# A change to a kernel

A Trainium2 kernel in raw Bass. Each change is traced through the code before it is run; then its result is given, and at the end why.

## The inputs

From the reference program:

~~~python
kernel_name = 'mk_adaln_d1_jaxref_r4_9c84b6'
~~~

The reference program's inputs, by name, type and shape:

~~~text
L0_attn_X: float32 [4, 512, 512]
L0_attn_W_in: float32 [1536, 512]
L0_attn_b_in: float32 [1536]
L0_attn_W_out: float32 [512, 512]
L0_attn_b_out: float32 [512]
L0_ffn_gate_w: float32 [64, 512]
L0_ffn_gu_w: float32 [64, 256, 512]
L0_ffn_dp_w: float32 [64, 512, 128]
L0_ffn_sh_gate_w: float32 [128, 512]
L0_ffn_sh_up_w: float32 [128, 512]
L0_ffn_sh_down_w: float32 [512, 128]
L0_ffn_sh_gate1_w: float32 [1, 512]
L0_c: float32 [4, 512]
L0_wmod: float32 [512, 3072]
~~~

## The kernel

This version passes the check below. Parts that the changes do not touch are left out, as marked.

~~~python
from contextlib import ExitStack
import numpy as np
import concourse.bass as bass
from concourse import mybir
ALU = mybir.AluOpType
ACT = mybir.ActivationFunctionType
F32 = mybir.dt.float32
BF16 = mybir.dt.bfloat16
I32 = mybir.dt.int32
U32 = mybir.dt.uint32
P = 128
BATCH = 4
SEQ = 512
D = 512
KC = D // P
TPB = SEQ // P
TOKENS = BATCH * SEQ
TILES = TOKENS // P
ROT = D // 2
HALF = ROT // 2
EXPERTS = 64
TOPK = 8
INNER = 128
EV = EXPERTS + 1
GU = 2 * INNER
WROW = KC * GU + D
WSLOTS = 4
SLOT_COLS = TOKENS // P
PAIRS = TOKENS * TOPK
XW = D + EXPERTS
EXPERT_TILES = TOKENS * TOPK // P + EXPERTS
PLAN = EXPERT_TILES + 8
# ... lines 33 to 38 stand in the diff
BACK = 5
SOON = 2
FIRST_SUMS = 2 * BACK
EARLY = 2
LATE = TOPK - EARLY
BY_PE = 4
NMOD = 6
LN_EPS = 1e-5
NEG = -3.0e38
ROOT_GUESS = 1.8348545e-20
C_ID, C_TRI, C_TRI65, C_FLAT = 0, 128, 256, 256 + EV
CONSTS = C_FLAT + PLAN
PICKS = [(7, 6, 5), (4, 3), (2, 1), (0,)]
PARTS = [(1, 4), (4, 6), (6, 8), (8, 27), (27, 46), (46, EXPERTS + 1)]
PART_OF_TILE = [0, 0, 0, 1, 1, 2, 2, 5]
class Tally:
    def __init__(self, sem, start=0):
        self.sem, self.start, self.n = sem, start, 0
    def mark(self, ins):
        ins.then_inc(self.sem, 1)
        self.n += 1
        return self.start + self.n
def build(nc, x_in, w_in, b_col, b_row, w_out, b_out, gates, experts, c_t, w_mod, tables, rope_rows,
          rope_cols, out):
    slots = nc.dram_tensor("slot_table", [P * EXPERTS * SLOT_COLS, 1], I32)
    h2_rows = nc.dram_tensor("h2_rows", [TOKENS, XW], F32)
    y_rows = nc.dram_tensor("y_rows", [PAIRS, D], F32)
    h2t_kept = nc.dram_tensor("h2t_kept", [P, KC * SEQ], F32)
    mod_rows = nc.dram_tensor("mod_rows", [BATCH, NMOD * D], F32)
    ctx = ExitStack()
    with ctx:
        def sb(name, shape, dt=F32):
            return ctx.enter_context(nc.sbuf_tensor(name, shape, dt))
        def sem(name):
            return ctx.enter_context(nc.semaphore(name))
        x = sb("x", [P, TILES * D])
        front = sb("front", [P, KC * NMOD * D])
        region = [front[:, i * KC * D:(i + 1) * KC * D] for i in range(NMOD)]
        wmod = [region[i].rearrange("p (k d) -> p k d", k=KC) for i in (0, 3, 4, 1, 2, 5)]
        hT = region[0].rearrange("p (k s) -> p k s", k=KC)
        qT = region[1].rearrange("p (k s) -> p k s", k=KC)
        woa = region[2].rearrange("p (k s) -> p k s", k=KC)
        kv = region[3].rearrange("p (i d) -> p i d", i=TPB)
        kb, vb, rope_t, res_t = (region[4][:, i * D:(i + 1) * D] for i in range(4))
        rope_q = [region[5][:, D:2 * D], region[5][:, 2 * D:3 * D]]
        shared_w = sb("shared_w", [P, WROW])
# ... lines 85 to 87 left out
        wqkv = sb("wqkv", [P, KC * 3 * D])
        win = wqkv[:, :].rearrange("p (k e) -> p k e", k=KC)
        down_w = [region[5][:, 3 * D:4 * D]]
# ... lines 91 to 105 left out
        ident = const[:, C_ID:C_ID + P]
# ... lines 107 to 110 left out
        pair = sb("pair", [P, TILES, TOPK], I32)
        first_row = sb("first_row", [P, EXPERTS], I32)
# ... lines 113 to 118 left out
        mean_var = sb("mean_var", [P, TILES, 2])
        rstd = sb("rstd", [P, TILES])
        shift = sb("shift", [P, TILES])
        std = sb("std", [P, TILES])
# ... lines 123 to 130 left out
        asum = sb("asum", [P, KC])
        logit = sb("logit", [P, TPB, EV])
        topv = sb("topv", [P, TPB, TOPK])
        ntop = sb("ntop", [P, TPB])
        replaced = sb("replaced", [P, TPB, EXPERTS])
        mask = sb("mask", [P, TPB, EV], BF16)
        seen = sb("seen", [P, TPB + 1, EV], BF16)
        etop = sb("etop", [P, TPB, EXPERTS])
        wtok = sb("wtok", [P, TPB, EXPERTS])
        esum = sb("esum", [P, TPB])
        esh = sb("esh", [P, TPB])
        rsum = sb("rsum", [P, TPB])
        sh1 = sb("sh1", [P, TPB])
        gate_sh = sb("gate_sh", [P, TILES])
        rank_i = sb("rank_i", [P, TPB, EXPERTS], I32)
        rank_c = sb("rank_c", [P, TPB, EXPERTS], I32)
        key = sb("key", [P, TPB, EXPERTS])
        ktop = sb("ktop", [P, TILES, TOPK])
        spot = sb("spot", [P, TPB, TOPK], I32)
        spot_p = sb("spot_p", [P, TPB, TOPK], I32)
        spot_c = sb("spot_c", [P, TPB, TOPK], I32)
        place = [sb(f"place{i}", [P, TPB, TOPK], I32) for i in range(2)]
        arow = region[5][0:1, 0:D]
        count_f = sb("count_f", [EV, 1])
        count_i = sb("count_i", [EV, 1], I32)
        tiles_i = sb("tiles_i", [EV, 1], I32)
        tiles_f = sb("tiles_f", [EV, 1])
        col_step = sb("col_step", [EV, 1])
        cum = sb("cum", [EV, 1])
        past = sb("past", [EV, PLAN])
        plan_f = sb("plan_f", [1, 2, PLAN])
        plan = sb("plan", [1, 2, PLAN], I32)
        cum_i = sb("cum_i", [1, EV], I32)
        rounds_f = sb("rounds_f", [1, 1])
        rounds_i = sb("rounds_i", [1, 1], I32)
        xg = [front[:, i * XW:(i + 1) * XW] for i in range(ROUND)]
        gid = sb("gid", [P, ROUND], I32)
# ... lines 168 to 174 stand in the diff
        back_half = [[(wqkv if h[0] >= 20 else front)[:, (h[0] % 20) * D:(h[0] % 20 + LATE // 2) * D]
                      .rearrange("p (k d) -> p k d", k=LATE // 2) for h in halves] for halves in back_at]
        back = [[half[:, k, :] for half in halves for k in range(LATE // 2)] for halves in back_half]
        early = ([wo[:, i, :] for i in range(4)] + [xn[:, i, :] for i in range(4)] + [h2[:, i, :] for i in range(4)]
                 + [rows_a[:, i, :] for i in range(3)] + [rows_b[:, i, :] for i in range(2)] + [bias_kv[:, i, :] for i in range(2)]
                 + [r[:, 2 * i:2 * i + 2, :].rearrange("p a c -> p (a c)") for r in (kcos, ksin) for i in range(2)]
                 + [qcos[:, :], qsin[:, :], shared_act[:, :], shared_inter[:, :]]
                 + [shared_w[:, i * D:(i + 1) * D] for i in range(3)] + [region[5][:, i * D:(i + 1) * D] for i in (2, 3)])
        early = [early[k * TILES:(k + 1) * TILES] for k in range(EARLY)]
        assert all(len(e) == TILES for e in early)
        modr = [h2[0:BATCH, 0:3, :], h2T[0:BATCH, 0:3, :]]
        bout_r = h2[0:BATCH, 3, :]
        first = [h2T[0:BATCH, 3, :], shared_inter[0:BATCH, :]]
        mod_t = [shared_w[0:BATCH, i * D:(i + 1) * D] for i in range(3)]
# ... lines 189 to 194 stand in the diff
        s_wmod_part = [sem(f"s_wmod0_{k}") for k in range(KC)]
        s_wmod = [sem(f"s_wmod{i}") for i in range(NMOD)]
        s_x0 = sem("s_x0")
        s_x1 = sem("s_x1")
        s_xrest = sem("s_xrest")
        s_win = [sem("s_win_q"), sem("s_win_k"), sem("s_win_v")]
        s_att = sem("s_att")
        s_late = sem("s_late")
        s_modw = sem("s_modw")
        s_rows_a = sem("s_rows_a")
        s_rows_b = sem("s_rows_b")
        s_rows_g = sem("s_rows_g")
        s_prefill = sem("s_prefill")
        s_h2w = sem("s_h2w")
        s_kept = sem("s_kept")
        s_again = sem("s_again")
        s_scat = [sem("s_scat0"), sem("s_scat1")]
        s_scat_last = [sem(f"s_scat_last{i}") for i in range(len(PICKS))]
        s_tbl = [sem(f"s_tbl{i}") for i in range(len(PARTS))]
        s_fill = sem("s_fill")
        s_silu = sem("s_silu")
        s_mod = sem("s_mod")
        s_modv = sem("s_modv")
        s_modT = sem("s_modT")
        s_modr = sem("s_modr")
        s_first = sem("s_first")
        s_cst = sem("s_cst")
        s_v = sem("s_v")
        s_vl = sem("s_vl")
        s_va = sem("s_va")
        s_vb = sem("s_vb")
        s_vq = sem("s_vq")
        s_vc = sem("s_vc")
        s_vd = sem("s_vd")
        s_mv = sem("s_mv")
        s_xn = sem("s_xn")
        s_pres = sem("s_pres")
# ... lines 232 to 257 left out
        s_sht = sem("s_sht")
# ... lines 259 to 286 left out
        s_xT = sem("s_xT")
        s_G = sem("s_G")
        s_sl = sem("s_sl")
        s_in = sem("s_in")
        s_I = sem("s_I")
        s_iT = sem("s_iT")
        s_d = sem("s_d")
# ... lines 294 to 307 left out
        x_tiles = x[:, :].rearrange("p (g d) -> p g d", g=TILES)
# ... lines 309 to 311 left out
        def x_at(g):
            return x[:, bass.ds(g * D, D)]
# ... lines 314 to 317 left out
        FIRST_TURN = (3, 5, 6, 7)
# ... lines 319 to 325 left out
        HT = TPB // 2
# ... lines 327 to 333 left out
        def rounds_used(eng):
            return eng.value_load(rounds_i[0:1, 0:1], min_val=0, max_val=ROUNDS - 1) + 1
        block = ctx.enter_context(nc.Block())
        @block.sync
        def _(sp):
# ... lines 339 to 383 left out
            sp.dma_start(slots[:, :].rearrange("(p c) w -> p (c w)", p=P), tbl[:, 0:EXPERTS * SLOT_COLS]).then_inc(s_prefill, 16)
# ... lines 385 to 405 left out
            def load_w(e):
                slot = (e & (WSLOTS - 1)) * WROW
                sp.dma_start(wqkv[:, bass.ds(slot, WROW)], experts[bass.ds(e, 1)].rearrange("o p w -> (o p) w")).then_inc(s_w, 16)
# ... lines 409 to 433 left out
            def next_w(e):
                done = sp.value_load(cum_i[0:1, bass.ds(e - WSLOTS, 1)], min_val=1, max_val=EXPERT_TILES)
                sp.wait_ge(s_d, done)
# ... lines 437 to 440 left out
            def all_landed(e):
                tiles = sp.value_load(cum_i[0:1, e:e + 1], min_val=e, max_val=EXPERT_TILES)
# ... lines 443 to 445 left out
            def read_early(k, groups):
                all_landed(EXPERTS - (TOPK - 1 - k))
# ... lines 448 to 451 left out
            with sp.Fori(WSLOTS + 1, EXPERTS - 3) as e:
                next_w(e)
            for e in range(EXPERTS - 3, EV):
                next_w(e)
                n = e - (EXPERTS - 3)
                read_early(n // 2, range(TILES // 2 * (n % 2), TILES // 2 * (n % 2 + 1)))
            all_landed(EXPERTS - LATE // 2)
            for g in range(3):
                read_back(g, 1)
            for g in range(3, BACK):
                done = sp.value_load(cum_i[0:1, EXPERTS - BACK + g:EXPERTS - BACK + g + 1], min_val=1, max_val=EXPERT_TILES)
                sp.wait_ge(s_d, done)
# ... lines 464 to 469 left out
            sp.wait_ge(s_w, 16 * EXPERTS)
            for g in range(BACK, BACK + SOON):
                refill_second(g)
            used = rounds_used(sp)
            for landed in s_sc:
                sp.wait_ge(landed, used * (16 * ROUND // YBUFS))
# ... lines 476 to 480 left out
            for g in range(TILES):
                if g + BACK < TILES:
# ... lines 483 to 488 left out
            sp.wait_ge(s_out, 16 * TILES)
        @block.gpsimd
        def _(pool):
            pool.iota(tbl[:, :], pattern=[[0, DUMMY_COL + 1]], base=PAIRS, channel_multiplier=0).then_inc(s_fill, 1)
            pool.iota(pair[:, :, :], pattern=[[P * TOPK, TILES], [1, TOPK]], base=0, channel_multiplier=TOPK).then_inc(s_fill, 1)
            pool.iota(first_row[:, :], pattern=[[TOKENS, EXPERTS]], base=0, channel_multiplier=0).then_inc(s_fill, 1)
            def put_pair(b, i, k, done):
                pool.indirect_dma_start(
                    out=slots[:, :], out_offset=bass.IndirectOffsetOnAxis(ap=place[b % 2][:, i, k:k + 1], axis=0),
# ... lines 498 to 519 left out
            def gather(t, s):
                if not (isinstance(t, int) and t < ROUND):
# ... lines 522 to 524 left out
                pool.indirect_dma_start(
                    out=xg[s], out_offset=None, in_=h2_rows[:, :],
                    in_offset=bass.IndirectOffsetOnAxis(ap=gid[:, s:s + 1], axis=0),
                    bounds_check=TOKENS - 1, oob_is_err=False).then_inc(s_xg[s], 16)
            def put_rows(t, s):
# ... lines 530 to 532 left out
                pool.indirect_dma_start(
                    out=y_rows[:, :], out_offset=bass.IndirectOffsetOnAxis(ap=sid[:, s:s + 1], axis=0),
# ... lines 535 to 559 left out
            used = rounds_used(pool)
            with pool.Fori(1, ROUNDS) as r:
                with pool.If(r < used):
                    round_pool(r)
            for n in range(AHEAD):
                pool.wait_ge(s_xg[n], used * 16 + 16)
            for k in range(EARLY):
                pool.wait_ge(s_early[k], 16 * TILES)
            for g in range(FIRST_SUMS, TILES):
                pool.tensor_tensor(early[0][g], early[0][g], early[1][g], ALU.add).then_inc(s_pool_sum, 1)
        @block.scalar
        def _(sc):
            sc.wait_ge(s_cT, 16)
            sc.activation(silu_c[:, :], cT[:, :], ACT.Silu).then_inc(s_silu, 1)
# ... lines 574 to 653 left out
            def shared_silu(b):
# ... lines 655 to 658 left out
                sc.activation(act_of[b], bank[gate_banks[b]][:, :], ACT.Silu).then_inc(s_shs, 1)
            norm1(0)
            turned_h(0)
            key_norms(0)
            take_q(0, range(0, 3))
            norm1(1)
            take_q(0, range(3, KC))
            turned_h(1)
            for b in range(BATCH):
                if b + 1 < BATCH:
                    norm2(b)
                    key_norms(b + 1, range(0, 1))
                    turned_h2(b, range(0, 2))
                    key_norms(b + 1, range(1, 2))
                    turned_h2(b, range(2, KC))
                    exponents(b)
                    key_norms(b + 1, range(2, TPB))
                    take_q(b + 1, range(0, 3))
                    if b + 2 < BATCH:
                        norm1(b + 2)
                    take_q(b + 1, range(3, KC))
                else:
                    norm2_half(b, 0)
                    turned_h2_half(b, 0)
                    norm2_half(b, 1)
                    turned_h2_half(b, 1)
                    exponents(b)
                if b + 2 < BATCH:
                    turned_h(b + 2, range(0, 2))
                if b == 0:
                    shared_silu(0)
                if b + 2 < BATCH:
                    turned_h(b + 2, range(2, KC))
            for b in range(1, BATCH):
                shared_silu(b)
            def take_x(t, s):
                sc.wait_ge(s_T, t + 1)
                if not (isinstance(t, int) and t < 4):
                    sc.wait_ge(s_G, t - 3)
# ... lines 698 to 706 stand in the diff
                    sc.wait_ge(s_in, t - ROUND + 1)
                    sc.wait_ge(s_sc[s % YBUFS], 16 * (ROUND // YBUFS) * r + 16 * (s // YBUFS - 1))
                e = ((col >> (SLOT_COLS.bit_length() - 1)) + (EXPERTS - 1)) & (EXPERTS - 1)
                sc.activation(wgt[:, s:s + 1], xg[s][:, bass.ds(e + D, 1)], ACT.Copy).then_inc(s_wgt, 1)
# ... lines 711 to 717 stand in the diff
                        sc.wait_ge(s_tbl[PART_OF_TILE[s]], 16)
                    else:
                        for i in range(3, len(PARTS)):
# ... lines 721 to 728 stand in the diff
            with sc.Fori(1, ROUNDS) as r:
                with sc.If(r < used):
                    round_act(r)
        @block.vector
        def _(ve):
            def step(t, ins):
                ve.wait_ge(t.sem, t.mark(ins))
            t0 = Tally(s_v)
            ve.memset(ones_bf[:, :], 1.0).then_inc(s_cst, 1)
            ve.memset(ones1[:, :], 1.0).then_inc(s_cst, 1)
            ve.memset(mask[:, :, 0:1], 1.0).then_inc(s_cst, 1)
            ve.memset(seen[:, TPB, :], 0.0).then_inc(s_cst, 1)
            def one_over_root(t, n, to, last, cols=slice(0, TPB)):
                step(t, ve.tensor_scalar(to.bitcast(I32), var[:, n, cols].bitcast(I32), 1, 0x7fffffff,
                                         ALU.logical_shift_right, ALU.bitwise_xor))
                step(t, ve.tensor_scalar(to, to, ROOT_GUESS, None, ALU.mult))
                for i in range(3):
                    step(t, ve.scalar_tensor_tensor(out=corr[:, n, cols], in0=to, scalar=-0.5, in1=to, op0=ALU.mult, op1=ALU.mult))
                    step(t, ve.tensor_tensor(corr[:, n, cols], corr[:, n, cols], var[:, n, cols], ALU.mult))
                    done = ve.scalar_tensor_tensor(out=to, in0=corr[:, n, cols], scalar=1.5, in1=to, op0=ALU.add, op1=ALU.mult)
                    if last is None or i < 2:
                        step(t, done)
                    else:
                        done.then_inc(last, 1)
            def stats1(b):
                t = Tally(s_vl, (2 * TPB + 13) * b)
                at = slice(b * TPB, (b + 1) * TPB)
                if b:
                    ve.wait_ge(s_mv, b)
                for i in range(TPB):
                    a = t.mark(ve.bn_stats(stats[:, i, :], x_at(b * TPB + i)))
                for i in range(TPB):
                    ve.wait_ge(s_vl, a - TPB + 1 + i)
                    apart(ve)
                    c = t.mark(ve.bn_aggr(mean_var[:, b * TPB + i, :], stats[:, i, :]))
                ve.wait_ge(s_vl, c)
                step(t, ve.tensor_scalar(var[:, 0, :], mean_var[:, at, 1], LN_EPS, None, ALU.add))
# ... lines 766 to 875 left out
            def places(b):
# ... lines 877 to 882 left out
                step(t, ve.tensor_tensor(rank_c[:, :, :], rank_i[:, :, :],
                                         first_row[:, :].unsqueeze(1).to_broadcast([P, TPB, EXPERTS]), ALU.bitwise_or))
# ... lines 885 to 894 left out
            def weights(b):
# ... lines 896 to 905 left out
                ve.tensor_tensor(wtok[:, :, :], wtok[:, :, :], rsum[:, :].unsqueeze(2).to_broadcast([P, TPB, EXPERTS]),
# ... lines 907 to 956 left out
            def places_half(b, j, t):
# ... lines 958 to 965 left out
                step(t, ve.tensor_tensor(rank_c[:, at, :], rank_i[:, at, :],
                                         first_row[:, :].unsqueeze(1).to_broadcast([P, HT, EXPERTS]), ALU.bitwise_or))
# ... lines 968 to 1002 left out
            def scale_down(b):
                ve.wait_ge(s_rows_g, 16 * BATCH)
                ve.wait_ge(s_shw, 16)
                ve.tensor_tensor(down_w[b], shared_w[:, KC * GU:WROW], rows_g[:, b, :], ALU.mult).then_inc(s_dw, 1)
            def shared_sum(b, tiles=range(TPB)):
                for i in tiles:
                    g = b * TPB + i
                    ve.wait_ge(s_shd, g + 1)
                    ve.scalar_tensor_tensor(out=x_at(g), in0=bank[down_banks[b][i]][:, :], scalar=gate_sh[:, g:g + 1],
                                            in1=x_at(g), op0=ALU.mult, op1=ALU.add).then_inc(s_sht, 1)
            def tokens(t, n):
                col = ve.value_load(plan[0:1, 0, bass.ds(t, 1)], min_val=0, max_val=DUMMY_COL)
                if not (isinstance(t, int) and t < ROUND):
                    ve.wait_ge(s_T, t - ROUND + 1)
                ve.tensor_scalar(gid[:, n:n + 1], tbl[:, bass.ds(col, 1)], TOPK.bit_length() - 1, None,
# ... lines 1018 to 1039 left out
            for b in range(BATCH):
# ... lines 1041 to 1066 left out
                else:
# ... lines 1068 to 1078 left out
                        choose_half(b, j, tc)
                        places_half(b, j, td)
                    finish_h2(ve, b)
                    weights(b)
                    ve.wait_ge(s_cnt, 1)
                    step(t0, ve.tensor_copy(count_i[:, :], bank[6][0:EV, 0:1]))
                    step(t0, ve.tensor_scalar(count_f[:, :], count_i[:, :], float(P - 1), None, ALU.add))
                    step(t0, ve.tensor_copy(count_i[:, :], count_f[:, :]))
                    step(t0, ve.tensor_scalar(tiles_i[:, :], count_i[:, :], 7, None, ALU.logical_shift_right))
                    step(t0, ve.tensor_copy(tiles_f[:, :], tiles_i[:, :]))
                    step(t0, ve.tensor_scalar(tiles_f[:, :], tiles_f[:, :], 1.0, None, ALU.max))
                    step(t0, ve.memset(tiles_f[0:1, :], 0.0))
                    step(t0, ve.tensor_scalar(col_step[:, :], tiles_f[:, :], -1.0, float(SLOT_COLS), ALU.mult, ALU.add))
                    ve.tensor_copy(tiles_f[:, :], tiles_f[:, :]).then_inc(s_ntile, 1)
                    ve.wait_ge(s_cum, 1)
                    step(t0, ve.tensor_copy(cum[:, :], bank[6][0:EV, 1:2]))
                    t0.mark(ve.tensor_copy(cum_i[:, :], bank[6][0:1, 8:8 + EV]))
                    step(t0, ve.tensor_scalar(rounds_f[:, :], bank[6][0:1, 8 + EV - 1:8 + EV], -1.0, None, ALU.add))
                    step(t0, ve.tensor_copy(rounds_i[:, :], rounds_f[:, :]))
                    step(t0, ve.tensor_scalar(rounds_i[:, :], rounds_i[:, :], ROUND.bit_length() - 1, None, ALU.logical_shift_right))
                    ve.tensor_scalar(past[:, :], const[0:EV, C_FLAT:C_FLAT + PLAN], cum[:, 0:1], None, ALU.is_ge).then_inc(s_past, 1)
                    shared_inner(KEPT)
                    ve.wait_ge(s_flat, 1)
                    t0.mark(ve.tensor_tensor(plan_f[:, 0, :], bank[7][0:1, 0:PLAN], const[0:1, C_FLAT:C_FLAT + PLAN], ALU.add))
                    step(t0, ve.tensor_scalar(plan_f[:, 1, :], bank[7][0:1, 256:256 + PLAN], float(EV - 1), None, ALU.min))
                    step(t0, ve.tensor_scalar(plan_f[:, 0, :], plan_f[:, 0, :], float(DUMMY_COL), None, ALU.min))
                    ve.tensor_copy(plan[:, 0, :], plan_f[:, 0, :]).then_inc(s_plan, 1)
                    ve.tensor_copy(plan[:, 1, :], plan_f[:, 1, :]).then_inc(s_plan, 1)
                    ve.wait_ge(s_plan, 2)
                    first_tokens(range(0, 3))
                    shared_inner(HELD)
                    shared_sum(KEPT)
                    first_tokens(range(3, 5))
                    shared_inner(LAST)
                    shared_sum(HELD)
                    shared_sum(LAST)
                    ve.wait_ge(s_sht, TILES)
# ... lines 1116 to 1125 stand in the diff
                if not (isinstance(t, int) and t < YBUFS):
                    ve.wait_ge(s_sc[s % YBUFS], 16 * (ROUND // YBUFS) * r + 16 * (s // YBUFS))
# ... lines 1128 to 1136 stand in the diff
                    if n < AHEAD:
                        first_tokens([n])
                    else:
                        if n == AHEAD:
                            for i in range(3, len(PARTS)):
                                ve.wait_ge(s_tbl[i], 16)
                        tokens(n, n % ROUND)
            def round_ve(r):
                for s in range(ROUND):
                    t = r * ROUND + s
                    if isinstance(r, int):
# ... lines 1148 to 1166 stand in the diff
                ve.wait_ge(s_fl[g % BACK][1], 16 * (g // BACK + 1))
                step(tf, ve.tensor_tensor(part[4], part[4], part[5], ALU.add))
                ve.tensor_tensor(into[g], into[g], part[4], ALU.add).then_inc(s_pre, 1)
            def early_pair(g):
                ve.tensor_tensor(early[0][g], early[0][g], early[1][g], ALU.add).then_inc(s_esum, 1)
            for k in range(EARLY):
                ve.wait_ge(s_early[k], 16 * TILES)
            for g in range(BACK):
                late_pair(g, early[1])
            ve.wait_ge(s_pre, BACK)
            for g in range(FIRST_SUMS):
                early_pair(g)
            for g in range(TILES):
                if g < FIRST_SUMS:
                    ve.wait_ge(s_esum, g + 1)
                else:
                    ve.wait_ge(s_pool_sum, g - FIRST_SUMS + 1)
                if g >= BACK:
                    late_pair(g, early[0])
                    ve.wait_ge(s_pre, g + 1)
                ve.wait_ge(s_ft, g + 1)
                step(tf, ve.tensor_tensor(early[0][g], early[0][g], sum_bank[g % BACK][:, :], ALU.add))
                step(tf, ve.tensor_tensor(early[0][g], early[0][g], rows_g[:, g // TPB, :], ALU.mult))
                ve.tensor_tensor(x_at(g), x_at(g), early[0][g], ALU.add).then_inc(s_fo, 1)
        @block.tensor
        def _(pe):
            pe.wait_ge(s_silu, 1)
            def modulate(m):
                if m:
                    pe.wait_ge(s_wmod[m], 16)
                for k in range(KC):
                    if m == 0:
                        pe.wait_ge(s_wmod_part[k], 16)
                    mm = pe.matmul(mod_bank[m], silu_c[:, k * BATCH:(k + 1) * BATCH], wmod[m][:, k, :],
                                   start=(k == 0), stop=(k == KC - 1))
                mm.then_inc(s_mod, 1)
            modulate(0)
            modulate(1)
            pe.wait_ge(s_const, 16)
            for c in range(KC):
                for i in range(TPB):
                    if c == 0:
                        pe.wait_ge(s_xn, i + 1)
                    mm = pe.transpose(bank[FIRST_TURN[c]][:, i * P:(i + 1) * P], xn[:, i, c * P:(c + 1) * P], ident)
                mm.then_inc(s_tpA, 1)
            pe.wait_ge(s_first, 1)
            for m in range(2):
                for c in range(KC):
                    at = (m * KC + c) * BATCH
                    mm = pe.transpose(bank[2][:, at:at + BATCH], first[m][:, c * P:(c + 1) * P], ident[0:BATCH, 0:BATCH])
            mm.then_inc(s_modT, 1)
            modulate(2)
            def turn_h(b, part=range(KC)):
                for c in part:
# ... lines 1221 to 1226 left out
                    for i in range(TPB):
                        if c == 0:
                            pe.wait_ge(s_xn, TPB * b + i + 1)
                        mm = pe.transpose(bank[c % 2][:, i * P:(i + 1) * P], xn[:, i, c * P:(c + 1) * P], ident)
                    mm.then_inc(s_tpA, 1)
            def keys_values(b, *groups):
                pe.wait_ge(s_hT, KC * (b + 1))
                if b >= 2:
                    pe.wait_ge(s_sht, TPB)
                for i, j in groups or [(i, j) for i in range(TPB) for j in range(2)]:
                    if i or b:
                        pe.wait_ge(s_kvr, 2 * TPB * b + 2 * (i - 1) + j + 1)
                    for k in range(KC):
                        mm = pe.matmul(bank[2 + j][:, :], hT[:, k, i * P:(i + 1) * P],
                                       win[:, k, (j + 1) * D:(j + 2) * D], start=(k == 0), stop=(k == KC - 1))
                    mm.then_inc(s_kv, 1)
            def queries(b, part=range(KC)):
                for c in part:
# ... lines 1245 to 1248 left out
                    for k in range(KC):
                        mm = pe.matmul(bank[4 + c % 2][:, :], win[:, k, c * P:(c + 1) * P], hT[:, k, :],
                                       start=(k == 0), stop=(k == KC - 1))
                    mm.then_inc(s_q, 1)
            def sum_keys(b):
# ... lines 1254 to 1257 left out
                for i in range(TPB):
                    mm = pe.matmul(bank[7][0:1, :], krn[:, i:i + 1], kv[:, i, :], start=(i == 0), stop=(i == TPB - 1))
                mm.then_inc(s_ar, 1)
            def turn_sums(b):
# ... lines 1262 to 1267 left out
                for c in range(KC):
                    mm = pe.matmul(bank[6][:, c:c + 1], arow[:, c * P:(c + 1) * P], ones1[0:1, :], start=True, stop=True)
                mm.then_inc(s_as, 1)
            def project(b, i):
# ... lines 1272 to 1277 left out
                for k in range(KC):
                    mm = pe.matmul(bank[4 + i % 2][:, :], qT[:, k, i * P:(i + 1) * P], woa[:, k, :],
                                   start=(k == 0), stop=(k == KC - 1))
                mm.then_inc(s_o, 1)
            def turn_h2(b, part=range(KC)):
# ... lines 1283 to 1286 left out
                for c in part:
                    if c >= 2:
                        pe.wait_ge(s_h2T, KC * b + c - 1)
                    for i in range(TPB):
                        mm = pe.transpose(bank[c % 2][:, i * P:(i + 1) * P], h2[:, i, c * P:(c + 1) * P], ident)
                    mm.then_inc(s_tpC, 1)
            def score(b):
# ... lines 1294 to 1297 left out
                for i in range(TPB):
                    for k in range(KC):
                        mm = pe.matmul(bank[7][:, i * EV:(i + 1) * EV], h2T[:, k, i * P:(i + 1) * P], gate_w[:, k, :],
                                       start=(k == 0), stop=(k == KC - 1))
                    mm.then_inc(s_g, 1)
            def turn_h2_half(b, j):
# ... lines 1304 to 1306 left out
                for c in range(KC):
                    for i in range(HT):
                        o = HT * P * (c % 2) + i * P
                        mm = pe.transpose(bank[c // 2][:, o:o + P], h2[:, HT * j + i, c * P:(c + 1) * P], ident)
                    if c % 2:
                        mm.then_inc(s_tpC, 1)
            def score_half(b, j):
# ... lines 1314 to 1316 left out
                for i in range(HT * j, HT * j + HT):
                    for k in range(KC):
                        mm = pe.matmul(bank[7][:, i * EV:(i + 1) * EV], xn[:, k, i * P:(i + 1) * P], gate_w[:, k, :],
                                       start=(k == 0), stop=(k == KC - 1))
                    mm.then_inc(s_g, 1)
            def shared_gate_up(b, halves=range(2)):
# ... lines 1323 to 1330 left out
                if b == KEPT:
                    pe.wait_ge(s_sht, TPB)
                for j in halves:
                    for k in range(KC):
                        at = k * GU + j * INNER
                        mm = pe.matmul(bank[gate_banks[b] + j][:, :], shared_w[:, at:at + INNER], h2T_of[b][:, k, :],
                                       start=(k == 0), stop=(k == KC - 1))
                if j == 1:
                    mm.then_inc(s_shg, 1)
            def shared_down(b, tiles=range(TPB)):
                pe.wait_ge(s_shi, b + 1)
                pe.wait_ge(s_dw, b + 1)
                for i in tiles:
                    if b == 0 and i >= 2:
                        pe.wait_ge(s_sht, i - 1)
                    if b == KEPT and i == 2:
                        pe.wait_ge(s_plan, 2)
                    if b == HELD and i >= 2:
                        pe.wait_ge(s_sht, TPB * KEPT + i - 1)
                    if b == LAST and i >= 2:
                        pe.wait_ge(s_sht, TPB * HELD + i - 1)
                    if b == LAST and i < 2:
                        pe.wait_ge(s_sht, TPB * KEPT + i + 3)
# ... lines 1354 to 1376 left out
            for m in range(2):
                for c in range(KC):
                    at = (m * KC + c) * BATCH
                    mm = pe.transpose(bank[0][:, at:at + BATCH], modr[1][:, m, c * P:(c + 1) * P], ident[0:BATCH, 0:BATCH])
            mm.then_inc(s_modT, 1)
# ... lines 1382 to 1403 left out
                    keys_values(b + 1, (1, 1))
                    turn_h2(b, range(2, KC))
                    keys_values(b + 1, (2, 0))
                    score(b)
                    keys_values(b + 1, (2, 1), (3, 0))
                    rank(b)
                    keys_values(b + 1, (3, 1))
                    queries(b + 1, range(0, 2))
                    sum_keys(b + 1)
                    queries(b + 1, range(2, 3))
                    turn_sums(b + 1)
                    queries(b + 1, range(3, KC))
                    if b == 0:
                        shared_gate_up(0)
                    if b + 2 < BATCH:
                        turn_h(b + 2, range(0, 2))
            shared_gate_up(KEPT)
            pe.wait_ge(s_rd, BATCH)
            pe.matmul(bank[6][0:EV, 0:1], seen[:, TPB, :], ones_bf[:, 0:1], start=True, stop=True).then_inc(s_cnt, 1)
            shared_gate_up(HELD, range(0, 1))
            pe.wait_ge(s_ntile, 1)
            pe.matmul(bank[6][0:EV, 1:2], const[0:EV, C_TRI65:C_TRI65 + EV], tiles_f[:, :], start=True, stop=True)
            pe.matmul(bank[6][0:1, 8:8 + EV], tiles_f[:, :], const[0:EV, C_TRI65:C_TRI65 + EV],
                      start=True, stop=True).then_inc(s_cum, 1)
            shared_gate_up(HELD, range(1, 2))
            pe.wait_ge(s_past, 1)
            pe.matmul(bank[7][0:1, 0:PLAN], col_step[:, :], past[:, :], start=True, stop=True)
            pe.matmul(bank[7][0:1, 256:256 + PLAN], ones1[0:EV, :], past[:, :], start=True, stop=True).then_inc(s_flat, 1)
            shared_down(KEPT)
            shared_gate_up(LAST)
            shared_down(HELD)
            shared_down(LAST)
            def turn(t, r, s):
                pe.wait_ge(s_xg[s], 16 * (r + 1))
                if not (isinstance(t, int) and t < 2):
                    pe.wait_ge(s_xT, t - 1)
                for k in range(KC):
# ... lines 1441 to 1462 stand in the diff
            def round_pe(r):
# ... lines 1464 to 1509 stand in the diff
            for g in range(TILES):
                if g >= BACK:
                    pe.wait_ge(s_fo, g - BACK + 1)
                    late_row(g, BY_PE - 1).then_inc(s_row3, 1)
                for k in range(BY_PE - 2):
                    late_row(g, k)
                late_row(g, BY_PE - 2).then_inc(s_ft, 1)
def _constants():
    c = np.zeros((P, CONSTS), np.float32)
    c[:, C_ID:C_ID + P] = np.eye(P)
    c[:, C_TRI:C_TRI + P] = np.triu(np.ones((P, P)), 1)
    c[:EV, C_TRI65:C_TRI65 + EV] = np.triu(np.ones((EV, EV)))
    c[:, C_FLAT:C_FLAT + PLAN] = np.arange(PLAN)
    inv = (1.0 / np.float32(10000.0) ** (np.arange(0, ROT, 2, dtype=np.float32) / np.float32(ROT))).astype(np.float32)
    freqs = np.arange(SEQ, dtype=np.float32)[:, None] * inv[None, :]
    cos = np.cos(freqs.astype(np.float64)).astype(np.float32)
    sin = np.sin(freqs.astype(np.float64)).astype(np.float32)
    by_row = lambda a: np.ascontiguousarray(a.reshape(TPB, P, ROT).transpose(1, 0, 2))
    rows = np.stack([by_row(np.concatenate([cos, cos], 1)), by_row(np.concatenate([-sin, sin], 1))])
    cols = np.ascontiguousarray(np.stack([cos.T, sin.T]))
    return c, rows, cols
def _layout(i):
    g = {n: np.asarray(a) for n, a in i.items()}
    order = np.concatenate([np.arange(0, ROT, 2), np.arange(1, ROT, 2), np.arange(ROT, D)])
    qkv = np.concatenate([order, D + order, 2 * D + order])
    chunks = lambda a: np.ascontiguousarray(a.reshape(KC, P, -1).transpose(1, 0, 2))
    w_in = chunks(g["L0_attn_W_in"][qkv].T)
    b_in = g["L0_attn_b_in"][qkv]
    w_out = chunks(g["L0_attn_W_out"].T[order])
    gates = chunks(np.concatenate([g["L0_ffn_sh_gate1_w"], g["L0_ffn_gate_w"]]).T)
    gu = np.concatenate([np.concatenate([g["L0_ffn_sh_gate_w"], g["L0_ffn_sh_up_w"]])[None], g["L0_ffn_gu_w"]])
    gu = gu.transpose(0, 2, 1).reshape(EV, KC, P, GU).transpose(0, 2, 1, 3).reshape(EV, P, KC * GU)
    dp = np.concatenate([g["L0_ffn_sh_down_w"][None], g["L0_ffn_dp_w"]]).transpose(0, 2, 1)
    experts = np.ascontiguousarray(np.concatenate([gu, dp], 2))
    c_t = np.ascontiguousarray(g["L0_c"].reshape(BATCH, KC, P).transpose(2, 1, 0).reshape(P, -1))
    w_mod = chunks(g["L0_wmod"])
    c, rows, cols = _constants()
# ... lines 1547 to 1564 left out
~~~

## The check

Each version is built for the chip and then run in the instruction-level simulator with its race detector on. The run must end, and the outputs must be finite and agree with the reference within bounds. A version can fail by a data race, a semaphore race, a deadlock, NaN or inf, wrong values, a read of memory that it has not written, or a refusal by the build. The simulator fills memory that was never written with NaN and refuses most reads of bytes that still belong to an earlier tile.

## Change 1, to the kernel above

~~~diff
--- before.py
+++ after.py
@@ -33,6 +33,10 @@
 ROUND = 8
 AHEAD = 7
 YBUFS = 4
+RING = 4
+TURN_AHEAD = 3
+INTER_BACK = 2
+DOWN_BACK = 4
 ROUNDS = EXPERT_TILES // ROUND
 assert AHEAD <= ROUND == PLAN - EXPERT_TILES
 DUMMY_COL = EV * SLOT_COLS
@@ -168,7 +172,8 @@
         sid = sb("sid", [P, ROUND], I32)
         wgt = sb("wgt", [P, ROUND])
         xT = [h2T[:, i, :].rearrange("p (k t) -> p k t", k=KC) for i in range(4)]
-        act, inter, iT = ([region[5][:, (2 * j + i) * P:(2 * j + i + 1) * P] for i in range(2)] for j in range(3))
+        act = [region[3][:, 3 * D + i * P:3 * D + (i + 1) * P] for i in range(RING)]
+        inter, iT = ([region[5][:, (RING * j + i) * P:(RING * j + i + 1) * P] for i in range(RING)] for j in range(2))
         yb = [region[4][:, i * D:(i + 1) * D] for i in range(YBUFS)]
         back_at = [((0, 1, 2), (9, 10, 11)), ((3, 4, 5), (12, 13, 14)), ((6, 7, 8), (23, 24, 25)),
                    ((16, 17, 18), (26, 27, 28)), ((20, 21, 22), (29, 30, 31))]
@@ -189,6 +194,9 @@
         bank = [ctx.enter_context(nc.psum_tensor(f"bank{i}", [P, 512], F32)) for i in range(8)]
         sum_bank = [bank[i] for i in (0, 1, 2, 3, 6)]
         mod_bank = [bank[m][0:BATCH, :] for m in (0, 1, 4, 6, 7, 0)]
+        tile_bank = [bank[i] for i in (2, 3, 6, 7)]
+        gu_bank = [b[:, 0:GU] for b in tile_bank]
+        inter_bank = [b[:, GU:GU + P] for b in tile_bank]
         s_const = sem("s_const")
         s_cT = sem("s_cT")
         s_small = sem("s_small")
@@ -698,9 +706,9 @@
                 sc.activation(h2T[:, s % 4, :], bank[s % 2][:, :], ACT.Copy).then_inc(s_xT, 1)
             def silu(t, s):
                 sc.wait_ge(s_G, t + 1)
-                if not (isinstance(t, int) and t < 2):
-                    sc.wait_ge(s_in, t - 1)
-                sc.activation(act[s % 2], bank[2 + s % 2][:, 0:INNER], ACT.Silu).then_inc(s_sl, 1)
+                if not (isinstance(t, int) and t < RING):
+                    sc.wait_ge(s_in, t - RING + 1)
+                sc.activation(act[s % RING], gu_bank[s % RING][:, 0:INNER], ACT.Silu).then_inc(s_sl, 1)
             def own_pairs(t, r, s):
                 col = sc.value_load(plan[0:1, 0, bass.ds(t, 1)], min_val=0, max_val=DUMMY_COL)
                 if not (isinstance(t, int) and t < ROUND):
@@ -711,7 +719,7 @@
                 sc.activation(sid[:, s:s + 1], tbl[:, bass.ds(col, 1)], ACT.Copy).then_inc(s_sid, 1)
             def round_act(r):
                 for s in range(ROUND):
-                    take_x(r * ROUND + s + 2, s + 2)
+                    take_x(r * ROUND + s + TURN_AHEAD, s + TURN_AHEAD)
                     if not isinstance(r, int):
                         pass
                     elif s + 1 < ROUND:
@@ -721,8 +729,8 @@
                             sc.wait_ge(s_tbl[i], 16)
                     own_pairs(r * ROUND + s, r, s)
                     silu(r * ROUND + s, s)
-            take_x(0, 0)
-            take_x(1, 1)
+            for n in range(TURN_AHEAD):
+                take_x(n, n)
             sc.wait_ge(s_plan, 2)
             round_act(0)
             used = rounds_used(sc)
@@ -1116,10 +1124,10 @@
             def gated(t, s):
                 ve.wait_ge(s_wgt, t + 1)
                 ve.wait_ge(s_sl, t + 1)
-                if not (isinstance(t, int) and t < 2):
-                    ve.wait_ge(s_I, t - 1)
-                ve.scalar_tensor_tensor(out=inter[s % 2], in0=bank[2 + s % 2][:, INNER:GU],
-                                        scalar=wgt[:, s:s + 1], in1=act[s % 2],
+                if not (isinstance(t, int) and t < RING):
+                    ve.wait_ge(s_I, t - RING + 1)
+                ve.scalar_tensor_tensor(out=inter[s % RING], in0=gu_bank[s % RING][:, INNER:GU],
+                                        scalar=wgt[:, s:s + 1], in1=act[s % RING],
                                         op0=ALU.mult, op1=ALU.mult).then_inc(s_in, 1)
             def take_y(t, r, s):
                 ve.wait_ge(s_d, t + 1)
@@ -1128,9 +1136,9 @@
                 ve.tensor_copy(yb[s % YBUFS], bank[4 + s % 2][:, :]).then_inc(s_y, 1)
             def take_inter(t, s):
                 ve.wait_ge(s_I, t + 1)
-                if not (isinstance(t, int) and t < 2):
-                    ve.wait_ge(s_d, t - 1)
-                ve.tensor_copy(iT[s % 2], bank[6 + s % 2][:, 0:P]).then_inc(s_iT, 1)
+                if not (isinstance(t, int) and t < RING):
+                    ve.wait_ge(s_d, t - RING + 1)
+                ve.tensor_copy(iT[s % RING], inter_bank[s % RING]).then_inc(s_iT, 1)
             LISTS = [(), (5,), (6,), (7, 8), (9, 10), (11, 12), (13,), (14,)]
             def first_lists(s):
                 for n in LISTS[s]:
@@ -1148,19 +1156,20 @@
                         first_lists(s)
                     else:
                         tokens(t + AHEAD, (s + AHEAD) % ROUND)
-                    if not (isinstance(t, int) and t < 1):
-                        take_inter(t - 1, (s - 1) % 2)
+                    if not (isinstance(t, int) and t < INTER_BACK):
+                        take_inter(t - INTER_BACK, (s - INTER_BACK) % ROUND)
                     gated(t, s)
-                    if not (isinstance(t, int) and t < 2):
-                        take_y(t - 2, r if s >= 2 else r - 1, (s - 2) % ROUND)
+                    if not (isinstance(t, int) and t < DOWN_BACK):
+                        take_y(t - DOWN_BACK, r if s >= DOWN_BACK else r - 1, (s - DOWN_BACK) % ROUND)
             round_ve(0)
             used = rounds_used(ve)
             with ve.Fori(1, ROUNDS) as r:
                 with ve.If(r < used):
                     round_ve(r)
-            take_inter(used * ROUND - 1, ROUND - 1)
-            take_y(used * ROUND - 2, used - 1, ROUND - 2)
-            take_y(used * ROUND - 1, used - 1, ROUND - 1)
+            for n in range(DOWN_BACK):
+                if n < INTER_BACK:
+                    take_inter(used * ROUND - INTER_BACK + n, ROUND - INTER_BACK + n)
+                take_y(used * ROUND - DOWN_BACK + n, used - 1, ROUND - DOWN_BACK + n)
             tf = Tally(s_fm)
             def late_pair(g, into):
                 part = back[g % BACK]
@@ -1441,22 +1450,23 @@
                     mm = pe.transpose(bank[s % 2][:, k * P:(k + 1) * P], xg[s][:, k * P:(k + 1) * P], ident)
                 mm.then_inc(s_T, 1)
             def gate_up(t, s, w):
+                if not (isinstance(t, int) and t < RING):
+                    pe.wait_ge(s_iT, t - RING + 1)
                 for k in range(KC):
-                    mm = pe.matmul(bank[2 + s % 2][:, 0:GU], xT[s % 4][:, k, :], wqkv[:, bass.ds(w + k * GU, GU)],
+                    mm = pe.matmul(gu_bank[s % RING], xT[s % 4][:, k, :], wqkv[:, bass.ds(w + k * GU, GU)],
                                    start=(k == 0), stop=(k == KC - 1))
                 mm.then_inc(s_G, 1)
             def down(t, s, w):
                 pe.wait_ge(s_iT, t + 1)
                 if not (isinstance(t, int) and t < 2):
                     pe.wait_ge(s_y, t - 1)
-                pe.matmul(bank[4 + s % 2][:, :], iT[s % 2], wqkv[:, bass.ds(w + KC * GU, D)],
+                pe.matmul(bank[4 + s % 2][:, :], iT[s % RING], wqkv[:, bass.ds(w + KC * GU, D)],
                           start=True, stop=True).then_inc(s_d, 1)
             def turn_inter(t, s):
                 pe.wait_ge(s_in, t + 1)
-                if not (isinstance(t, int) and t < 2):
-                    pe.wait_ge(s_iT, t - 1)
-                pe.transpose(bank[6 + s % 2][:, 0:P], inter[s % 2], ident).then_inc(s_I, 1)
-            kept = [pe.alloc_register(n) for n in ("pe_last_but_one_at", "pe_last_at", "pe_next_at", "pe_next_loads")]
+                pe.transpose(inter_bank[s % RING], inter[s % RING], ident).then_inc(s_I, 1)
+            kept = [pe.alloc_register(f"pe_at_{DOWN_BACK - n}_back") for n in range(DOWN_BACK + 1)]
+            kept_loads = pe.alloc_register("pe_next_loads")
             def expert_of(t):
                 e = pe.value_load(plan[0:1, 1, bass.ds(t, 1)], min_val=1, max_val=EXPERTS)
                 return (e & (WSLOTS - 1)) * WROW, e * 16
@@ -1464,46 +1474,47 @@
                 again = not isinstance(r, int)
                 w, loaded = {}, {}
                 if again:
-                    for i in range(3):
-                        w[i - 2] = pe.snap(kept[i], min_val=0, max_val=(WSLOTS - 1) * WROW)
-                    loaded[0] = pe.snap(kept[3], min_val=16, max_val=16 * EXPERTS)
+                    for i in range(DOWN_BACK + 1):
+                        w[i - DOWN_BACK] = pe.snap(kept[i], min_val=0, max_val=(WSLOTS - 1) * WROW)
+                    loaded[0] = pe.snap(kept_loads, min_val=16, max_val=16 * EXPERTS)
                 else:
                     w[0], loaded[0] = expert_of(r * ROUND)
                 for s in range(ROUND):
                     t = r * ROUND + s
-                    turn(t + 2, r + (s + 2) // ROUND, (s + 2) % ROUND)
+                    turn(t + TURN_AHEAD, r + (s + TURN_AHEAD) // ROUND, (s + TURN_AHEAD) % ROUND)
                     pe.wait_ge(s_w, loaded[s])
                     pe.wait_ge(s_xT, t + 1)
                     if not again and s == 0:
                         pe.wait_ge(s_sht, TPB * (HELD + 1))
+                    if not again and s == 2:
+                        pe.wait_ge(s_sht, TILES)
                     gate_up(t, s, w[s])
                     w[s + 1], loaded[s + 1] = expert_of(t + 1)
-                    if not again and s == 1:
-                        pe.wait_ge(s_sht, TILES)
-                    if again or t >= 1:
-                        turn_inter(t - 1, (s - 1) % 2)
-                    if again or t >= 2:
-                        down(t - 2, (s - 2) % 2, w[s - 2])
-                for i in range(3):
-                    pe.reg_mov(kept[i], w[ROUND - 2 + i])
-                pe.reg_mov(kept[3], loaded[ROUND])
+                    if again or t >= INTER_BACK:
+                        turn_inter(t - INTER_BACK, (s - INTER_BACK) % ROUND)
+                    if again or t >= DOWN_BACK:
+                        down(t - DOWN_BACK, (s - DOWN_BACK) % ROUND, w[s - DOWN_BACK])
+                for i in range(DOWN_BACK + 1):
+                    pe.reg_mov(kept[i], w[ROUND - DOWN_BACK + i])
+                pe.reg_mov(kept_loads, loaded[ROUND])
             pe.wait_ge(s_plan, 2)
             pe.wait_ge(s_shi, BATCH)
-            turn(0, 0, 0)
-            turn(1, 0, 1)
+            for n in range(TURN_AHEAD):
+                turn(n, 0, n)
             round_pe(0)
             used = rounds_used(pe)
             with pe.Fori(1, ROUNDS) as r:
                 with pe.If(r < used):
                     round_pe(r)
             end = used * ROUND
-            turn_inter(end - 1, 1)
-            for n in range(2):
-                down(end - 2 + n, n, pe.snap(kept[n], min_val=0, max_val=(WSLOTS - 1) * WROW))
+            for n in range(DOWN_BACK):
+                if n < INTER_BACK:
+                    turn_inter(end - INTER_BACK + n, ROUND - INTER_BACK + n)
+                down(end - DOWN_BACK + n, ROUND - DOWN_BACK + n, pe.snap(kept[n], min_val=0, max_val=(WSLOTS - 1) * WROW))
             def late_row(g, k):
                 pe.wait_ge(s_fl[g % BACK][k // (LATE // 2)], 16 * (g // BACK + 1))
                 return pe.matmul(sum_bank[g % BACK][:, :], ident, back[g % BACK][k], start=(k == BY_PE - 1), stop=(k == BY_PE - 2))
-            pe.wait_ge(s_xT, end + 2)
+            pe.wait_ge(s_xT, end + TURN_AHEAD)
             apart(pe)
             for g in range(BACK):
                 late_row(g, BY_PE - 1).then_inc(s_row3, 1)
~~~

### Trace

1. Hunks in order.
- Constants: `RING = 4`, `TURN_AHEAD = 3`, `INTER_BACK = 2`, `DOWN_BACK = 4`.
- `act` moves to `region[3]` columns 1536..2047; `inter` and `iT` fill `region[5]` columns 0..511 and 512..1023.
- `tile_bank` is banks 2, 3, 6, 7; `gu_bank` is columns 0..255, `inter_bank` columns 256..383 of the same bank.
- `silu` and `round_act`: ring of 4, `take_x` three ahead, prologue of three.
- `gated`, `take_inter`: ring of 4 with waits `t - 3`.
- `round_ve` and its epilogue: lags 2 and 4.
- TensorE: `gate_up` gains an `s_iT` wait, `turn_inter` loses one; five `kept` registers plus `kept_loads`; `s_sht >= TILES` moves before `gate_up(2)`; epilogue and `s_xT >= end + 3`.

2. Steady order per step t. TensorE: `turn(t+3)`, `gate_up(t)`, `turn_inter(t-2)`, `down(t-4)`. ScalarE: `take_x(t+3)`, `own_pairs(t)`, `silu(t)`. VectorE: `tokens(t+7)`, `take_inter(t-2)`, `gated(t)`, `take_y(t-4)`.
Is there a cycle? `take_x(t+3)` waits `s_G >= t`, met by `gate_up(t-1)`. `gate_up(t)` waits `s_iT >= t-3`, that is `take_inter(t-4)` of VectorE step t-2. `take_inter(t-2)` needs `turn_inter(t-2)`, which needs `gated(t-2)`, two VectorE steps back. `gated(t)` waits `s_I >= t-3`, `turn_inter(t-4)`. `down(t-4)` waits `s_y >= t-5`, `take_y(t-6)` of step t-2. `take_inter(u)` waits `s_d >= u-3`, `down(u-4)`, issued at TensorE step u, while `take_inter(u)` runs at step u+2. Each of these waits points to an earlier step, that of `take_inter(t-2)` by way of `turn_inter(t-2)` in the same step.

3. Sharing one PSUM bank. The Trainium skill, "PSUM — Partial Sum Buffer", states that two engines on one bank and quadrant collide even at disjoint columns, reads included. Bank chain for tile 5 (slot 1, bank 3): `gate_up(5)`; `silu(5)` waits `s_G >= 6`; `gated(5)` waits `s_sl >= 6`; `turn_inter(5)` waits `s_in >= 6`; `take_inter(5)` waits `s_I >= 6`; `gate_up(9)` waits `s_iT >= 6`. Every hand-over carries a wait on an increment attached to the producer. The removed `s_iT` wait of `turn_inter(9)` is covered by that of `gate_up(9)` earlier on TensorE. The transpose's clearing of written-bits falls between groups: `gate_up` issues its four matmuls together, with `start=(k == 0)`.

4. First use of banks 6 and 7. `gate_up(2)` writes bank 6 after `s_sht >= TILES`; before the change the first write there followed the same wait. The plan reads of banks 6 and 7 precede `s_plan >= 2`. Banks 2 and 3 keep `s_sht >= TPB * (HELD + 1)`. The third `turn` writes bank 0 behind `s_xT >= 1`.

5. Placement of `act`. `xg[7]` ends at 8 × 576 = 4608 in `front`. `region[3]` starts at 6144, so `act` covers 7680..8191, block 15 of 512 columns. The `back_at` starts in `front` are 0, 9, 3, 12, 6, 16, three blocks each: 0..14 and 16..18. Block 15 is untouched. One earlier use of it, as `kv[:, 3, :]`, is the read by `sum_keys` on TensorE, which finishes before `gate_up(0)`, and `silu(0)` waits for that. Whether `down_w` for later batches lies in `region[3]` is decided in lines 91 to 105, left out. Reuse: `silu(t)` waits `s_in >= t-3`, the last reader `gated(t-4)`.

6. Placement of `inter` and `iT`. Old use of `region[5]` ended at 6 × 128 = 768; new use ends at 1024. `early` takes `region[5]` blocks 2 and 3, from 1024, so no overlap. Columns 768..1023 belong to `rope_q[0]` (512..1023), whose first half the old `iT` already overwrote; the rope work ends before the expert rounds. Each slot is written by `gated` or `take_inter` before TensorE reads it.

7. The weight ring. `next_w(e)` waits `s_d >= cum_i[e - 4]`; with the inclusive triangle this is all downs of experts up to e-4. Every expert has at least one tile (`ALU.max` with 1.0). Suppose expert e starts at tile t. TensorE blocks at `pe.wait_ge(s_w, loaded[s])` in step t having issued downs only through tile t-5, so `s_d` reaches at most t-4. The load needs `s_d >= cum[e-4]`, and t = cum[e-1], so cum[e-1] - cum[e-4] must be at least 4. If experts e-3, e-2, e-1 each hold one tile the difference is 3 and the load never issues. With the old lag of 2, `s_d` reached t-2 and 3 sufficed always. So the change hangs exactly when three consecutive experts each have at most 128 pairs. The mean load is 16384 / 64 = 256 pairs, twice that limit. The inputs' routing is not printed; adaLN-modulated routing can be skewed, but three adjacent experts under half the mean is the less likely case. A further `s_w` wait inside `next_w` is in lines 437 to 440, left out.

8. Gathers and scatters on GpSimd. `round_pool` is unchanged and left out. `turn(t+3)` needs `gather(t+3)`, and `put_rows(u)` needs `take_y(u)`, now at step u+4. If the pool order is `gather(t+7)` with `put_rows` of some lagged tile v, `take_y(v)` needs TensorE step v+4, whose `turn(v+7)` needs `gather(v+7)`. That holds when `gather(v+7)` is issued before `put_rows(v)`, which `AHEAD = 7` = 3 + 4 just allows; `gather(v+7)` needs `tokens(v+7)` at VectorE step v, earlier than `take_y(v)`. The exact order is not printed.

9. `own_pairs(t)` waits `s_sc` for `16*2*r + 16*(s//4 - 1)`: for t = 8, `s_sc[0] >= 16`, `put_rows(0)`, from VectorE step 4. For t = 12, `s_sc[0] >= 32`, tile 4, step 8. Both precede. `take_y(u)` waits for `put_rows(u-4)`, done in step u.

10. First round. `LISTS` gives `tokens(5)` at VectorE step 1, needed by `turn(5)` at TensorE step 2. VectorE step 0's `gated(0)` needs only TensorE step 0, with `turn(3)` and tokens 0..4 issued earlier. `tokens(8)` at step 3 waits `s_T >= 1` and is needed at TensorE step 5. `tokens(11)` at step 5 serves TensorE step 8. `take_x(s+3)` ahead of the `s_tbl` waits needs only TensorE progress. All are met in order.

11. Epilogue, with end = used × 8. Turns total end+3, as do `take_x`, matching `s_xT >= end + 3`; gathers reach end+6. TensorE: `turn_inter(end-2)`, `down(end-4)`, `turn_inter(end-1)`, `down(end-3)`, `down(end-2)`, `down(end-1)`. VectorE mirrors this. `down(end-2)` waits `s_y >= end-3`, `take_y(end-4)`, already issued. `kept[0..3]` hold `w[4..7]`, tiles end-4..end-1, and `kept[4]` holds `w[8]`, the next `w[0]`. `late_row` writes banks 2, 3, 6: tiles end-4, end-3, end-2; `down(end-1)` waited `s_iT >= end`, after all of those readers. Slots: s = 4..7 gives `s % 4` = 0..3 and `s % 2` consistent with t.

12. Registers. TensorE now snaps six values per round and keeps offsets four steps; the Trainium skill does not say how many registers the engine has.

13. Weighing. The printed waits close every bank hand-over and the slot reuse of `act`, `inter` and `iT`; the riskiest new access, `gate_up` overwriting the bank that `take_inter` reads, is closed by `pe.wait_ge(s_iT, t - RING + 1)`. The open risk is the data-dependent hang of step 7, then the unprinted pool order of step 8. Neither is certain, so a pass is the likelier result.

Verdict before the run: it passes the check (chance of passing: 62 in 100).

### Result

The version passed the check.

## Why change 1 passed

A near version failed with a data race:

~~~text
PsumBankConflict: PSUM bank conflict (core 0): PE WRITE(bank3) and the earlier Activation READ(bank3) both use PSUM bank 3, partitions 0-31, and nothing orders them: the earlier instruction is Activation instruction #144 and engine PE is only synchronized with Activation instructions through #141.
Prior Instruction I-1780 : ACT Activation wait:S[s_G]>=4 out=[dt.float32@front_set+8064:[[12288, 128], [1, 128]]] in=[dt.float32@bank3_set+256:[[512, 128], [1, 128]], 0, 1, 0] func=ActivationFunctionType.Silu  update:S[s_sl]++1
[cut]
~~~

From that version to this one:

~~~diff
--- before.py
+++ after.py
@@ -195,6 +195,7 @@
         sum_bank = [bank[i] for i in (0, 1, 2, 3, 6)]
         mod_bank = [bank[m][0:BATCH, :] for m in (0, 1, 4, 6, 7, 0)]
-        gu_bank = [bank[2 + i % 2][:, i // 2 * GU:(i // 2 + 1) * GU] for i in range(RING)]
-        inter_bank = [bank[6 + i % 2][:, i // 2 * P:(i // 2 + 1) * P] for i in range(RING)]
+        tile_bank = [bank[i] for i in (2, 3, 6, 7)]
+        gu_bank = [b[:, 0:GU] for b in tile_bank]
+        inter_bank = [b[:, GU:GU + P] for b in tile_bank]
         s_const = sem("s_const")
         s_cT = sem("s_cT")
@@ -1450,4 +1451,6 @@
                 mm.then_inc(s_T, 1)
             def gate_up(t, s, w):
+                if not (isinstance(t, int) and t < RING):
+                    pe.wait_ge(s_iT, t - RING + 1)
                 for k in range(KC):
                     mm = pe.matmul(gu_bank[s % RING], xT[s % 4][:, k, :], wqkv[:, bass.ds(w + k * GU, GU)],
@@ -1462,6 +1465,4 @@
             def turn_inter(t, s):
                 pe.wait_ge(s_in, t + 1)
-                if not (isinstance(t, int) and t < RING):
-                    pe.wait_ge(s_iT, t - RING + 1)
                 pe.transpose(inter_bank[s % RING], inter[s % RING], ident).then_inc(s_I, 1)
             kept = [pe.alloc_register(f"pe_at_{DOWN_BACK - n}_back") for n in range(DOWN_BACK + 1)]
@@ -1486,8 +1487,8 @@
                     if not again and s == 0:
                         pe.wait_ge(s_sht, TPB * (HELD + 1))
+                    if not again and s == 2:
+                        pe.wait_ge(s_sht, TILES)
                     gate_up(t, s, w[s])
                     w[s + 1], loaded[s + 1] = expert_of(t + 1)
-                    if not again and s == INTER_BACK:
-                        pe.wait_ge(s_sht, TILES)
                     if again or t >= INTER_BACK:
                         turn_inter(t - INTER_BACK, (s - INTER_BACK) % ROUND)
~~~

The easiest place to break is the deeper ring in PSUM. The deciding rule is from the Trainium skill, "PSUM — Partial Sum Buffer": two engines on one bank and quadrant collide even at disjoint columns. This version gives each ring slot a whole bank, `tile_bank = [bank[i] for i in (2, 3, 6, 7)]`. Each bank passes along one chain: `gate_up`, `silu`, `gated`, `turn_inter`, `take_inter`. Then `pe.wait_ge(s_iT, t - RING + 1)` holds `gate_up(t)` until `take_inter(t-4)` has left the bank.

The near version used `bank[2 + i % 2][:, i // 2 * GU:(i // 2 + 1) * GU]`, so slots 1 and 3 shared bank 3. The message's `I-1780` waits `s_G>=4`, reads `bank3_set+256` and writes `front_set+8064` (7680 + 3 × 128): `silu(3)`. The TensorE writer is cut from the message, but the waits single out `gate_up(5)`, slot 1, columns 0..255 of bank 3: `gate_up(3)` precedes the read, and `gate_up(7)` follows a wait on `s_in >= 5`. Before it TensorE has waited `s_in >= 3` only, covering `silu(2)`, and `s_xT >= 7`, a `take_x(6)` that ScalarE issues before `silu(3)`. The message's numbers fit: #141 is `take_x(6)`, the two activations of `own_pairs(3)` follow, and #144 is `silu(3)`. The original kernel was protected by lag 1: `turn_inter(t-2)` waited `s_in >= t-1` before `gate_up(t)` reused the bank. With `INTER_BACK = 2` that cover slips one tile. The pass is the simulator's; a chip run is not run.

The trace in hindsight. Step 3 decided it: the bank-level rule and the chain ending at `gate_up(9)` waiting `s_iT >= 6`. One word of step 7 is false, "exactly": `next_w` runs only for `e` from `WSLOTS + 1` to `EXPERTS`, so the stall needs its three one-tile experts among experts 2 to 63, and the triples 1 to 3 and 62 to 64 do not cause it. Steps 5, 7 and 8 rested on left-out lines (`down_w`, the rest of `next_w`, `round_pool`); step 6's end of the rope work is also unprinted. The result settles, for these inputs in the simulator, that those lines fit, that the extra TensorE registers of step 12 build, and that step 7's weight-ring stall did not occur. That stall, three consecutive one-tile experts giving 3 where 4 is needed, still follows from the printed waits; inputs that route so are not run.

To carry over. When a raw Bass pipeline's ring or lags are deepened, list every access to each PSUM bank, not to each column range, and find for each change of engine the wait that orders it. Recount as well any reuse that an old lag covered indirectly, including slot rings whose refill waits on the lagged stage.
